# A change to a kernel

A Trainium2 kernel in raw Bass. Each change is traced through the code before it is run; then its result is given, and at the end why.

## The inputs

The reference program's inputs, by name, type and shape:

~~~text
r_dense_features: float32 [512, 128]
ids: int32 [512, 26]
tbl_0: float32 [1000, 128]
tbl_1: float32 [12500, 128]
tbl_2: float32 [1250, 128]
tbl_3: float32 [1000, 128]
tbl_4: float32 [1000, 128]
tbl_5: float32 [1000, 128]
tbl_6: float32 [125000, 128]
tbl_7: float32 [1000, 128]
tbl_8: float32 [1250, 128]
tbl_9: float32 [12500, 128]
tbl_10: float32 [1250, 128]
tbl_11: float32 [1000, 128]
tbl_12: float32 [12500, 128]
tbl_13: float32 [12500, 128]
tbl_14: float32 [12500, 128]
tbl_15: float32 [1000, 128]
tbl_16: float32 [12500, 128]
tbl_17: float32 [1000, 128]
tbl_18: float32 [1000, 128]
tbl_19: float32 [1000, 128]
tbl_20: float32 [12500, 128]
tbl_21: float32 [1000, 128]
tbl_22: float32 [1250, 128]
tbl_23: float32 [1250, 128]
tbl_24: float32 [1250, 128]
tbl_25: float32 [1250, 128]
W_top1: float32 [607, 512]
b_top1: float32 [512]
W_top2: float32 [512, 256]
b_top2: float32 [256]
W_top3: float32 [256, 1]
~~~

## The kernel

This version passes the check below.

~~~python
from contextlib import ExitStack
import concourse.bass as bass
from concourse import mybir
BATCH = 512
FEATURES = 26
DIM = 128
TILE = 128
TILES = BATCH // TILE
HIDDEN1 = 512
HIDDEN2 = 256
SLOT_PITCH = 32
ONEHOT_TABLES = [0, 3, 4, 5, 7, 11, 15, 17, 18, 19, 21]
ONEHOT_ROWS = 1000
ROW_CHUNKS = 8
ROW_PARTS = ONEHOT_ROWS // ROW_CHUNKS
ROW_PIECES = [(0, 112), (112, ROW_PARTS)]
TABLE_BUFFERS = 3
IDS_AHEAD = 3
SLOTS = FEATURES + 1
GATHERED_TABLES = [f for f in range(FEATURES) if f not in ONEHOT_TABLES]
N_ONEHOT = len(ONEHOT_TABLES)
N_GATHERED = len(GATHERED_TABLES)
DENSE_SLOT = N_ONEHOT
FIRST_GATHERED_SLOT = N_ONEHOT + 1
SLOT_FEATURE = ONEHOT_TABLES + [FEATURES] + GATHERED_TABLES
COLUMNS = SLOTS - 1
PAIR_CHUNKS = -(-COLUMNS // 4)
def dlrm_tower(nc, gather_ids, onehot_ids, spread, tables, dense_t, w_pairs, w_dense, small, w2, identity,
               out):
    F32, I32 = mybir.dt.float32, mybir.dt.int32
    F16, F32R = mybir.dt.float16, mybir.dt.float32r
    ALU, ACT = mybir.AluOpType, mybir.ActivationFunctionType
    BATCH_T = 4
    BATCHES = -(-N_GATHERED // BATCH_T)
    BATCH_SIZE = [min(BATCH_T, N_GATHERED - BATCH_T * b) for b in range(BATCHES)]
    GROUP = 4
    GROUPS = TILE // GROUP
    WARMING = 48
    CHUNKS1 = HIDDEN1 // 128
    CHUNKS2 = HIDDEN2 // 128
    BANK_BLOCKS = CHUNKS1 - 1
    ctx = ExitStack()
    with ctx:
        def sb(name, shape, dt=F32):
            return ctx.enter_context(nc.sbuf_tensor(name, shape, dt))
        def pb(name, shape):
            return ctx.enter_context(nc.psum_tensor(name, shape, F32))
        def sem(name):
            return ctx.enter_context(nc.semaphore(name))
        gather_idx = sb("gather_idx", [128, TILES, N_GATHERED], I32)
        rows = sb("rows", [128, 2, N_GATHERED, DIM])
        embT = sb("embT", [128, BATCH, SLOT_PITCH])
        pairs = sb("pairs", [128, 2, PAIR_CHUNKS, TILE])
        ident = sb("ident", [128, 128])
        ids_i = sb("ids_i", [N_ONEHOT + 1, BATCH], I32)
        ids_r = sb("ids_r", [N_ONEHOT + 1, BATCH], F32R)
        spread_f = sb("spread_f", [N_ONEHOT + 1, N_ONEHOT, ROW_PARTS])
        spread_r = sb("spread_r", [N_ONEHOT + 1, N_ONEHOT, ROW_PARTS], F32R)
        ids_h = sb("ids_h", [ROW_PARTS, N_ONEHOT, BATCH], F16)
        warmed = sb("warmed", [128, 128], F16)
        zeros = sb("zeros", [128, 128], F16)
        table = sb("table", [ROW_PARTS, TABLE_BUFFERS, ROW_CHUNKS, DIM])
        high = sb("high", [ROW_PARTS, 2, ROW_CHUNKS, DIM], F32R)
        low = sb("low", [ROW_PARTS, 2, ROW_CHUNKS, DIM], F32R)
        onehot = sb("onehot", [ROW_PARTS, 2, ROW_CHUNKS, BATCH], F32R)
        denseT = sb("denseT", [128, BATCH])
        wp = sb("wp", [128, PAIR_CHUNKS, HIDDEN1])
        wd = sb("wd", [128, 2, HIDDEN1])
        w2s = sb("w2s", [128, CHUNKS1, HIDDEN2])
        smalls = sb("smalls", [128, CHUNKS1 + 2 * CHUNKS2])
        b1s, b2s = smalls[:, 0:CHUNKS1], smalls[:, CHUNKS1:CHUNKS1 + CHUNKS2]
        w3s = smalls[:, CHUNKS1 + CHUNKS2:CHUNKS1 + 2 * CHUNKS2]
        h1 = sb("h1", [128, 2, CHUNKS1, TILE])
        h2 = sb("h2", [128, 2, CHUNKS2, TILE])
        y = sb("y", [1, BATCH])
        turned = [pb(f"turned{i}", [128, BATCH_T, TILE]) for i in range(2)]
        dots = pb("dots", [128, GROUPS, SLOT_PITCH])
        mlp = [[pb(f"mlp{s}_{i}", [128, 512]) for i in range(2)] for s in range(2)]
        half = BATCH // SLOT_PITCH
        relative = [mlp[1][i] for i in range(2)]
        selected = [dots[:, half * i:half * (i + 1), :].rearrange("p a b -> p (a b)") for i in range(2)]
        gather_ids_loaded = sem("gather_ids_loaded")
        ident_loaded = sem("ident_loaded")
        spread_loaded = sem("spread_loaded")
        onehot_ids_loaded = sem("onehot_ids_loaded")
        first_loaded = [sem(f"first_loaded{i}") for i in range(2)]
        table_loaded = [sem(f"table_loaded{i}") for i in range(TABLE_BUFFERS)]
        mlp_loaded = sem("mlp_loaded")
        dense_loaded = sem("dense_loaded")
        gathered = [[sem(f"gathered{i}_{b}") for b in range(BATCHES)] for i in range(2)]
        zeros_ready = sem("zeros_ready")
        ids_rounded = sem("ids_rounded")
        spread_rounded = sem("spread_rounded")
        ids_spread = sem("ids_spread")
        ids_relative = sem("ids_relative")
        high_ready = sem("high_ready")
        low_ready = sem("low_ready")
        onehot_ready = sem("onehot_ready")
        table_selected = sem("table_selected")
        table_placed = sem("table_placed")
        dense_placed = sem("dense_placed")
        weights_added = sem("weights_added")
        transposed = sem("transposed")
        batch_placed = [sem("batch_placed_act"), sem("batch_placed_dve")]
        pairs_zeroed = sem("pairs_zeroed")
        dots_done = sem("dots_done")
        dots_copied = [sem("dots_copied_act"), sem("dots_copied_dve")]
        layer1_done = sem("layer1_done")
        h1_ready = [sem("h1_ready_act"), sem("h1_ready_dve")]
        layer2_done = sem("layer2_done")
        h2_ready = [sem("h2_ready_act"), sem("h2_ready_dve")]
        layer3_done = sem("layer3_done")
        y_ready = sem("y_ready")
        stored = sem("stored")
        def parts(i):
            return [(0, ROW_CHUNKS // 2), (ROW_CHUNKS // 2, ROW_CHUNKS)] if i == 0 else [(0, ROW_CHUNKS)]
        def parts_before(i, chunk=0):
            return sum(len(parts(n)) for n in range(i)) + sum(first <= chunk for first, _ in parts(i))
        def parts_of(i):
            return sum(len(parts(n)) for n in range(i))
        def loads_of(i):
            return i // TABLE_BUFFERS + (i % TABLE_BUFFERS > 0)
        NAMES = {"T": "table", "D": "dots", "B": "batch", "P": "dense", "L": "layer1", "M": "layer2", "Y": "layer3"}
        STEPS = [(NAMES[w[0]], *map(int, w[1:].split("."))) for w in """
            T0 T1 B0.0 T2 B0.1 T3 T4 B0.2 T5 B0.3 T6 B1.0 T7 B1.1 T8 T9 B1.2 T10
            D0 P0 B1.3 L0 D1 B2.0 M0 P1 B2.1 Y0 L1 B2.2 M1 B2.3 Y1
            D2 P2 B3.0 B3.1 L2 B3.2 M2 B3.3 Y2
            D3 P3 L3 M3 Y3""".split()]
        def batch_no(t, b):
            return t * BATCHES + b
        def batch_placer(n):
            return 0 if n < 2 * BATCHES else n % 2
        def placed_by(engine, n):
            return sum(batch_placer(b) == engine for b in range(n))
        MLP_LOADS = [(smalls[:, :], small), (wd[:, :, :], w_dense), (w2s[:, :, :], w2)]
        MLP_LOADS += [(wp[:, c:last, :], w_pairs[:, c:last, :]) for c, last in ((0, 4), (4, PAIR_CHUNKS))]
        MLP_LOADED = 16 * len(MLP_LOADS)
        block = ctx.enter_context(nc.Block())
        @block.sync
        def _(sp):
            def load_rows(i, first, last, done):
                rows_of_part = tables[ONEHOT_TABLES[i]][:, :].rearrange("(p c) d -> p c d", c=ROW_CHUNKS)
                for a, b in ROW_PIECES:
                    sp.dma_start(table[a:b, i % TABLE_BUFFERS, first:last, :], rows_of_part[a:b, first:last, :]
                                 ).then_inc(done, 16)
            def load_table(i):
                if i >= TABLE_BUFFERS:
                    sp.wait_ge(low_ready, parts_of(i - TABLE_BUFFERS + 1))
                load_rows(i, 0, ROW_CHUNKS, table_loaded[i % TABLE_BUFFERS])
            def load_weights(n):
                dst, src = MLP_LOADS[n]
                sp.dma_start(dst, src).then_inc(mlp_loaded, 16)
            sp.dma_start(gather_idx[:, :, :], gather_ids).then_inc(gather_ids_loaded, 16)
            for n, (first, last) in enumerate(parts(0)):
                load_rows(0, first, last, first_loaded[n])
            load_table(1)
            load_table(2)
            sp.dma_start(ident[:, :], identity).then_inc(ident_loaded, 16)
            load_table(3)
            load_table(4)
            sp.dma_start(denseT[:, :], dense_t).then_inc(dense_loaded, 16)
            load_table(5)
            for n in range(len(MLP_LOADS)):
                load_table(6 + n)
                load_weights(n)
            sp.wait_ge(y_ready, TILES)
            sp.dma_start(out, y[0:1, :]).then_inc(stored, 16)
            sp.wait_ge(stored, 16)
        @block.gpsimd
        def _(pool):
            pool.wait_ge(gather_ids_loaded, 16)
            for t in range(TILES):
                for n in range(N_GATHERED):
                    b = n // BATCH_T
                    if t >= 2 and n % BATCH_T == 0:
                        pool.wait_ge(transposed, batch_no(t - 2, b) + 1)
                    pool.indirect_dma_start(
                        out=rows[:, t % 2, n, :], out_offset=None, in_=tables[GATHERED_TABLES[n]][:, :],
                        in_offset=bass.IndirectOffsetOnAxis(ap=gather_idx[:, t, n:n + 1], axis=0),
                    ).then_inc(gathered[t % 2][b], 16)
        def hidden(t, m):
            return mlp[t % 2][m // BANK_BLOCKS][:, (m % BANK_BLOCKS) * TILE:(m % BANK_BLOCKS + 1) * TILE]
        def place_batch(eng, copy, engine, t, b):
            eng.wait_ge(transposed, batch_no(t, b) + 1)
            n, s = BATCH_SIZE[b], FIRST_GATHERED_SLOT + BATCH_T * b
            bank = turned[batch_no(t, b) % 2]
            copy(embT[:, t * TILE:(t + 1) * TILE, s:s + n].rearrange("p b s -> p s b"),
                 bank[:, 0:n, :]).then_inc(batch_placed[engine], 1)
        def copy_dots(eng, copy, engine, t):
            eng.wait_ge(dots_done, t + 1)
            if t == 0:
                eng.wait_ge(pairs_zeroed, 1)
            if t >= 2:
                eng.wait_ge(layer1_done, 2 * (t - 1))
            for j in (2 * engine, 2 * engine + 1):
                block_of_j = dots[32 * j:32 * j + COLUMNS, :, 0:COLUMNS]
                for r in range(4):
                    chunks = -(-(COLUMNS - r) // 4)
                    last = copy(pairs[32 * r:32 * r + COLUMNS, t % 2, 0:chunks, GROUPS * j:GROUPS * (j + 1)],
                                block_of_j[:, :, r::4].rearrange("p g c -> p c g"))
            last.then_inc(dots_copied[engine], 1)
        @block.scalar
        def _(act):
            def copy(dst, src):
                return nc.scalar.copy(dst, src)
            def relate_ids(i):
                act.wait_ge(ids_spread, i + 1)
                nc.scalar.copy(ids_h[:, i, :], relative[i % 2][0:ROW_PARTS, :]).then_inc(ids_relative, 1)
            def split_high(i):
                for n, (first, last) in enumerate(parts(i)):
                    if i == 0:
                        act.wait_ge(first_loaded[n], 16 * len(ROW_PIECES))
                    else:
                        act.wait_ge(table_loaded[i % TABLE_BUFFERS], 16 * len(ROW_PIECES) * loads_of(i))
                    if i >= 2:
                        act.wait_ge(table_selected, i - 1)
                    nc.scalar.copy(high[:, i % 2, first:last, :], table[:, i % TABLE_BUFFERS, first:last, :]
                                   ).then_inc(high_ready, 1)
            def step(kind, t, i=0):
                if kind == "table":
                    if t + 2 < N_ONEHOT:
                        split_high(t + 2)
                    if t + IDS_AHEAD < N_ONEHOT:
                        relate_ids(t + IDS_AHEAD)
                    act.wait_ge(table_selected, t + 1)
                    nc.scalar.copy(embT[:, :, t], selected[t % 2]).then_inc(table_placed, 1)
                elif kind == "batch" and batch_placer(batch_no(t, i)) == 0:
                    place_batch(act, copy, 0, t, i)
                elif kind == "dots":
                    copy_dots(act, copy, 0, t)
                elif kind == "layer1":
                    if t == 0:
                        act.wait_ge(mlp_loaded, MLP_LOADED)
                    act.wait_ge(layer1_done, 2 * t + 1)
                    for m in range(BANK_BLOCKS):
                        last = nc.scalar.activation(h1[:, t % 2, m, :], hidden(t, m), ACT.Relu, bias=b1s[:, m:m + 1])
                    last.then_inc(h1_ready[0], 1)
                elif kind == "layer2":
                    act.wait_ge(layer2_done, CHUNKS2 * t + 1)
                    nc.scalar.activation(h2[:, t % 2, 0, :], mlp[t % 2][0][:, 0:TILE], ACT.Relu,
                                         bias=b2s[:, 0:1]).then_inc(h2_ready[0], 1)
            act.dma_start(ids_i[:, :], onehot_ids).then_inc(onehot_ids_loaded, 16)
            act.dma_start(spread_f[:, :, :], spread).then_inc(spread_loaded, 16)
            act.wait_ge(zeros_ready, 1)
            nc.scalar.activation(warmed[:, :], zeros[:, :], ACT.Identity)
            act.wait_ge(onehot_ids_loaded, 16)
            nc.scalar.copy(ids_r[:, :], ids_i[:, :]).then_inc(ids_rounded, 1)
            relate_ids(0)
            split_high(0)
            relate_ids(1)
            split_high(1)
            relate_ids(2)
            for s in STEPS:
                step(*s)
        @block.vector
        def _(dve):
            def copy(dst, src):
                return nc.vector.tensor_copy(dst, src)
            def make_onehot(i, first, last):
                if i >= 2:
                    dve.wait_ge(table_selected, i - 1)
                dve.wait_ge(ids_relative, i + 1)
                for c in range(first, last):
                    nc.vector.tensor_scalar(onehot[:, i % 2, c, :], ids_h[:, i, :], float(c),
                                            None, ALU.is_equal).then_inc(onehot_ready, 1)
            def split_low(i, first, last):
                dve.wait_ge(high_ready, parts_before(i, first))
                if i >= 2:
                    dve.wait_ge(table_selected, i - 1)
                nc.vector.tensor_tensor(low[:, i % 2, first:last, :], table[:, i % TABLE_BUFFERS, first:last, :],
                                        high[:, i % 2, first:last, :].bitcast(F32), ALU.subtract
                                        ).then_inc(low_ready, 1)
            def step(kind, t, i=0):
                if kind == "table":
                    if t + 1 < N_ONEHOT:
                        make_onehot(t + 1, 0, 2)
                        split_low(t + 1, 0, ROW_CHUNKS)
                        make_onehot(t + 1, 2, ROW_CHUNKS)
                    if t == 2:
                        dve.wait_ge(dense_loaded, 16)
                        nc.vector.tensor_copy(embT[:, :, DENSE_SLOT], denseT[:, :]).then_inc(dense_placed, 1)
                    if t + 1 == N_ONEHOT:
                        dve.wait_ge(mlp_loaded, MLP_LOADED)
                        nc.vector.tensor_tensor(wd[:, 0, :], wd[:, 0, :], wd[:, 1, :], ALU.add
                                                ).then_inc(weights_added, 1)
                elif kind == "batch" and batch_placer(batch_no(t, i)) == 1:
                    place_batch(dve, copy, 1, t, i)
                elif kind == "dots":
                    copy_dots(dve, copy, 1, t)
                elif kind == "layer1":
                    dve.wait_ge(layer1_done, 2 * (t + 1))
                    for m in range(BANK_BLOCKS, CHUNKS1):
                        last = nc.vector.tensor_scalar(h1[:, t % 2, m, :], hidden(t, m), b1s[:, m:m + 1], 0.0,
                                                       ALU.add, ALU.max)
                    last.then_inc(h1_ready[1], 1)
                elif kind == "layer2":
                    dve.wait_ge(layer2_done, CHUNKS2 * (t + 1))
                    nc.vector.tensor_scalar(h2[:, t % 2, 1, :], mlp[t % 2][1][:, 0:TILE], b2s[:, 1:2], 0.0,
                                            ALU.add, ALU.max).then_inc(h2_ready[1], 1)
                elif kind == "layer3":
                    dve.wait_ge(layer3_done, t + 1)
                    nc.vector.tensor_copy(y[0:1, t * TILE:(t + 1) * TILE], mlp[t % 2][0][0:1, 3 * TILE:4 * TILE]
                                          ).then_inc(y_ready, 1)
            nc.vector.memset(zeros[:, :], 0.0).then_inc(zeros_ready, 1)
            nc.vector.memset(pairs[:, :, :, :], 0.0).then_inc(pairs_zeroed, 1)
            dve.wait_ge(spread_loaded, 16)
            nc.vector.tensor_copy(spread_r[:, :, :], spread_f[:, :, :]).then_inc(spread_rounded, 1)
            for first, last in parts(0):
                make_onehot(0, first, last)
                split_low(0, first, last)
            for s in STEPS:
                step(*s)
        @block.tensor
        def _(pe):
            def cols(m):
                return slice(128 * m, 128 * (m + 1))
            def spread_ids(i):
                if i == 0:
                    pe.wait_ge(ids_rounded, 1)
                    pe.wait_ge(spread_rounded, 1)
                if i >= 2:
                    pe.wait_ge(ids_relative, i - 1)
                nc.tensor.matmul(relative[i % 2][0:ROW_PARTS, :], spread_r[:, i, :], ids_r[:, :], start=True, stop=True
                                 ).then_inc(ids_spread, 1)
            def step(kind, t, i=0):
                if kind == "table":
                    if t + IDS_AHEAD < N_ONEHOT:
                        spread_ids(t + IDS_AHEAD)
                    if t >= 2:
                        pe.wait_ge(table_placed, t - 1)
                    for c in range(ROW_CHUNKS):
                        pe.wait_ge(onehot_ready, t * ROW_CHUNKS + c + 1)
                        for part, ready in ((high, high_ready), (low, low_ready)):
                            if c in [first for first, _ in parts(t)]:
                                pe.wait_ge(ready, parts_before(t, c))
                            last = nc.tensor.matmul(selected[t % 2], part[:, t % 2, c, :], onehot[:, t % 2, c, :],
                                                    start=(part is high and c == 0),
                                                    stop=(part is low and c == ROW_CHUNKS - 1))
                    last.then_inc(table_selected, 1)
                elif kind == "batch":
                    n = batch_no(t, i)
                    if n == 0:
                        pe.wait_ge(ident_loaded, 16)
                    pe.wait_ge(gathered[t % 2][i], 16 * BATCH_SIZE[i] * (t // 2 + 1))
                    if n >= 2:
                        placer = batch_placer(n - 2)
                        pe.wait_ge(batch_placed[placer], placed_by(placer, n - 1))
                    for m in range(BATCH_SIZE[i]):
                        last = nc.tensor.transpose(turned[n % 2][:, m, :], rows[:, t % 2, BATCH_T * i + m, :],
                                                   ident[:, :])
                    last.then_inc(transposed, 1)
                elif kind == "dots":
                    for engine in range(2):
                        pe.wait_ge(batch_placed[engine], placed_by(engine, batch_no(t + 1, 0)))
                    if t == 0:
                        pe.wait_ge(table_placed, N_ONEHOT)
                        pe.wait_ge(dense_placed, 1)
                    if t >= 1:
                        for engine in range(2):
                            pe.wait_ge(dots_copied[engine], t)
                    for g in range(GROUPS):
                        for j in range(GROUP):
                            s = t * TILE + GROUPS * j + g
                            last = nc.tensor.matmul(dots[32 * j:32 * j + COLUMNS, g, 0:COLUMNS],
                                                    embT[:, s, 0:COLUMNS], embT[:, s, 1:SLOTS],
                                                    start=True, stop=True)
                    last.then_inc(dots_done, 1)
                elif kind == "dense":
                    if t == 0:
                        pe.wait_ge(mlp_loaded, MLP_LOADED)
                        pe.wait_ge(weights_added, 1)
                    if t >= 2:
                        pe.wait_ge(y_ready, t - 1)
                    for m in range(CHUNKS1):
                        nc.tensor.matmul(hidden(t, m), wd[:, 0, cols(m)], denseT[:, t * TILE:(t + 1) * TILE],
                                         start=(m % BANK_BLOCKS == 0), stop=False, skip_group_check=True)
                elif kind == "layer1":
                    for engine in range(2):
                        pe.wait_ge(dots_copied[engine], t + 1)
                    for m in range(CHUNKS1):
                        for c in range(PAIR_CHUNKS):
                            last = nc.tensor.matmul(hidden(t, m), wp[:, c, cols(m)], pairs[:, t % 2, c, :],
                                                    start=False, stop=(c == PAIR_CHUNKS - 1), skip_group_check=True)
                        if m >= BANK_BLOCKS - 1:
                            last.then_inc(layer1_done, 1)
                elif kind == "layer2":
                    pe.wait_ge(h1_ready[0], t + 1)
                    for m in range(CHUNKS2):
                        for c in range(CHUNKS1):
                            if m == 0 and c == BANK_BLOCKS:
                                pe.wait_ge(h1_ready[1], t + 1)
                            last = nc.tensor.matmul(mlp[t % 2][m][:, 0:TILE], w2s[:, c, 128 * m:128 * (m + 1)],
                                                    h1[:, t % 2, c, :], start=(c == 0), stop=(c == CHUNKS1 - 1))
                        last.then_inc(layer2_done, 1)
                elif kind == "layer3":
                    for c in range(CHUNKS2):
                        pe.wait_ge(h2_ready[c], t + 1)
                        last = nc.tensor.matmul(mlp[t % 2][0][0:1, 3 * TILE:4 * TILE], w3s[:, c:c + 1],
                                                h2[:, t % 2, c, :], start=(c == 0), stop=(c == CHUNKS2 - 1))
                    last.then_inc(layer3_done, 1)
            pe.wait_ge(zeros_ready, 1)
            for _ in range(WARMING):
                nc.tensor.matmul(mlp[0][0][:, 0:128], zeros[:, :], zeros[:, :], start=True, stop=True)
            for i in range(IDS_AHEAD):
                spread_ids(i)
            for s in STEPS:
                step(*s)
def pair_row(a, b):
    a, b = min(a, b), max(a, b)
    if b == FEATURES:
        return DIM + a
    return DIM + FEATURES + a * (2 * FEATURES - a - 1) // 2 + b - a - 1
def kernel(**inputs):
    import numpy as np
    import concourse.bacc as bacc
    from concourse.bass_utils import run_bass_kernel_spmd
    ids = np.asarray(inputs["ids"])
    w1 = np.asarray(inputs["W_top1"])
    place = np.full((128, PAIR_CHUNKS), w1.shape[0])
    for k in range(COLUMNS):
        for f in range(k + 1):
            row = pair_row(SLOT_FEATURE[f], SLOT_FEATURE[k + 1])
            place[32 * (k % 4) + f, k // 4] = row
    padded = np.concatenate([w1, np.zeros((1, HIDDEN1), w1.dtype)])
    spread = np.zeros((N_ONEHOT + 1, N_ONEHOT, ROW_PARTS), np.float32)
    for i in range(N_ONEHOT):
        spread[i, i, :] = 1.0
    spread[N_ONEHOT] = np.arange(0, -ONEHOT_ROWS, -ROW_CHUNKS)
    arrays = {
        "gather_ids": ids[:, GATHERED_TABLES].reshape(TILES, TILE, N_GATHERED).transpose(1, 0, 2),
        "onehot_ids": np.concatenate([ids[:, ONEHOT_TABLES].T, np.ones((1, BATCH), ids.dtype)]),
        "spread": spread,
        "dense_t": np.asarray(inputs["r_dense_features"]).T,
        "w_pairs": padded[place],
        "w_dense": np.stack([w1[0:DIM], w1[w1.shape[0] - DIM:]], axis=1),
        "small": np.concatenate([np.asarray(inputs[n]).reshape(-1, 128).T for n in ("b_top1", "b_top2", "W_top3")],
                                axis=1),
        "w2": np.asarray(inputs["W_top2"]).reshape(-1, 128, HIDDEN2).transpose(1, 0, 2),
        "identity": np.eye(128, dtype=np.float32),
    }
    arrays |= {f"tbl_{f}": np.asarray(inputs[f"tbl_{f}"]) for f in range(FEATURES)}
    arrays = {n: np.ascontiguousarray(a) for n, a in arrays.items()}
    nc = bacc.Bacc("TRN2", target_bir_lowering=False, num_devices=1)
    aps = {n: nc.dram_tensor(n, a.shape, mybir.dt.from_np(a.dtype), kind="ExternalInput").ap()
           for n, a in arrays.items()}
    out = nc.dram_tensor("out", (1, BATCH), mybir.dt.float32, kind="ExternalOutput").ap()
    dlrm_tower(nc, aps["gather_ids"], aps["onehot_ids"], aps["spread"],
               [aps[f"tbl_{f}"] for f in range(FEATURES)], aps["dense_t"], aps["w_pairs"], aps["w_dense"],
               aps["small"], aps["w2"], aps["identity"], out)
    r = run_bass_kernel_spmd(nc, [arrays], core_ids=[0])
    return r.results[0]["out"].reshape(BATCH, 1)
~~~

## The check

Each version is built for the chip and then run in the instruction-level simulator with its race detector on. The run must end, and the outputs must be finite and agree with the reference within bounds. A version can fail by a data race, a semaphore race, a deadlock, NaN or inf, wrong values, a read of memory that it has not written, or a refusal by the build. The simulator fills memory that was never written with NaN and refuses most reads of bytes that still belong to an earlier tile. The race detector takes semaphore waits and drains, with what follows from them, as order. Queue order serves between TensorE's matmuls and transposes, except in the row-tile case below; on another engine it does not order a compute instruction's write after an earlier compute instruction's read, whatever the distance. It also counts as data races, when nothing orders them, two engines on one PSUM bank and 32-partition quadrant, reads included; two matmuls from different row tiles of one tiling mode into one bank and quadrant; and two Pool instructions in which different Q7 cores both read or both write the same 16 partitions, the cores being counted from each operand's start partition. A wait on an engine's compute instruction covers its earlier compute instructions. Most reads of SBUF or PSUM bytes last written under another tensor's name are refused, padding included.

## Change 1, to the kernel above

~~~diff
--- before.py
+++ after.py
@@ -15,7 +15,8 @@
 ROW_PARTS = ONEHOT_ROWS // ROW_CHUNKS
 ROW_PIECES = [(0, 112), (112, ROW_PARTS)]
 TABLE_BUFFERS = 3
-IDS_AHEAD = 3
+ID_ROWS = 32
+IDS_AHEAD = 2
 SLOTS = FEATURES + 1
 GATHERED_TABLES = [f for f in range(FEATURES) if f not in ONEHOT_TABLES]
 N_ONEHOT = len(ONEHOT_TABLES)
@@ -52,10 +53,9 @@
         embT = sb("embT", [128, BATCH, SLOT_PITCH])
         pairs = sb("pairs", [128, 2, PAIR_CHUNKS, TILE])
         ident = sb("ident", [128, 128])
-        ids_i = sb("ids_i", [N_ONEHOT + 1, BATCH], I32)
-        ids_r = sb("ids_r", [N_ONEHOT + 1, BATCH], F32R)
-        spread_f = sb("spread_f", [N_ONEHOT + 1, N_ONEHOT, ROW_PARTS])
-        spread_r = sb("spread_r", [N_ONEHOT + 1, N_ONEHOT, ROW_PARTS], F32R)
+        ids_i = sb("ids_i", [ID_ROWS, BATCH], I32)
+        ids_f = sb("ids_f", [128, BATCH], F16)
+        spread_f = sb("spread_f", [128, N_ONEHOT, ROW_PARTS], F16)
         ids_h = sb("ids_h", [ROW_PARTS, N_ONEHOT, BATCH], F16)
         warmed = sb("warmed", [128, 128], F16)
         zeros = sb("zeros", [128, 128], F16)
@@ -89,8 +89,8 @@
         dense_loaded = sem("dense_loaded")
         gathered = [[sem(f"gathered{i}_{b}") for b in range(BATCHES)] for i in range(2)]
         zeros_ready = sem("zeros_ready")
-        ids_rounded = sem("ids_rounded")
-        spread_rounded = sem("spread_rounded")
+        ids_padded = sem("ids_padded")
+        ids_converted = sem("ids_converted")
         ids_spread = sem("ids_spread")
         ids_relative = sem("ids_relative")
         high_ready = sem("high_ready")
@@ -120,12 +120,13 @@
             return sum(len(parts(n)) for n in range(i))
         def loads_of(i):
             return i // TABLE_BUFFERS + (i % TABLE_BUFFERS > 0)
-        NAMES = {"T": "table", "D": "dots", "B": "batch", "P": "dense", "L": "layer1", "M": "layer2", "Y": "layer3"}
+        NAMES = {"T": "table", "D": "dots", "B": "batch", "P": "dense", "L": "layer1", "M": "layer2", "Y": "layer3",
+                 "X": "mixed"}
         STEPS = [(NAMES[w[0]], *map(int, w[1:].split("."))) for w in """
-            T0 T1 B0.0 T2 B0.1 T3 T4 B0.2 T5 B0.3 T6 B1.0 T7 B1.1 T8 T9 B1.2 T10
-            D0 P0 B1.3 L0 D1 B2.0 M0 P1 B2.1 Y0 L1 B2.2 M1 B2.3 Y1
-            D2 P2 B3.0 B3.1 L2 B3.2 M2 B3.3 Y2
-            D3 P3 L3 M3 Y3""".split()]
+            T0 T1 B0.0 T2 B0.1 T3 T4 B0.2 T5 B0.3 T6 B1.0 T7 B1.1 T8 B1.2 T9 B1.3 T10
+            D0 P0 B2.0 P1 B2.1 X0 B2.2 M0 B2.3 Y0
+            X1 P2 B3.0 B3.1 M1 B3.2 Y1 B3.3
+            X2 P3 M2 Y2 L3 M3 Y3""".split()]
         def batch_no(t, b):
             return t * BATCHES + b
         def batch_placer(n):
@@ -168,6 +169,7 @@
             sp.wait_ge(stored, 16)
         @block.gpsimd
         def _(pool):
+            nc.gpsimd.memset(pairs[:, :, :, :], 0.0).then_inc(pairs_zeroed, 1)
             pool.wait_ge(gather_ids_loaded, 16)
             for t in range(TILES):
                 for n in range(N_GATHERED):
@@ -180,25 +182,28 @@
                     ).then_inc(gathered[t % 2][b], 16)
         def hidden(t, m):
             return mlp[t % 2][m // BANK_BLOCKS][:, (m % BANK_BLOCKS) * TILE:(m % BANK_BLOCKS + 1) * TILE]
+        def layer2_out(t, m):
+            return mlp[t % 2][0][:, m * TILE:(m + 1) * TILE]
         def place_batch(eng, copy, engine, t, b):
             eng.wait_ge(transposed, batch_no(t, b) + 1)
             n, s = BATCH_SIZE[b], FIRST_GATHERED_SLOT + BATCH_T * b
             bank = turned[batch_no(t, b) % 2]
             copy(embT[:, t * TILE:(t + 1) * TILE, s:s + n].rearrange("p b s -> p s b"),
                  bank[:, 0:n, :]).then_inc(batch_placed[engine], 1)
-        def copy_dots(eng, copy, engine, t):
+        def copy_dots(eng, copy, engine, t, parts_of_tile):
             eng.wait_ge(dots_done, t + 1)
             if t == 0:
                 eng.wait_ge(pairs_zeroed, 1)
             if t >= 2:
-                eng.wait_ge(layer1_done, 2 * (t - 1))
-            for j in (2 * engine, 2 * engine + 1):
+                eng.wait_ge(layer1_done, CHUNKS1 * (t - 1))
+            for j in parts_of_tile:
                 block_of_j = dots[32 * j:32 * j + COLUMNS, :, 0:COLUMNS]
                 for r in range(4):
                     chunks = -(-(COLUMNS - r) // 4)
                     last = copy(pairs[32 * r:32 * r + COLUMNS, t % 2, 0:chunks, GROUPS * j:GROUPS * (j + 1)],
                                 block_of_j[:, :, r::4].rearrange("p g c -> p c g"))
-            last.then_inc(dots_copied[engine], 1)
+            if parts_of_tile[-1] == 2 * engine + 1:
+                last.then_inc(dots_copied[engine], 1)
         @block.scalar
         def _(act):
             def copy(dst, src):
@@ -218,38 +223,37 @@
                                    ).then_inc(high_ready, 1)
             def step(kind, t, i=0):
                 if kind == "table":
+                    if t + IDS_AHEAD < N_ONEHOT:
+                        relate_ids(t + IDS_AHEAD)
                     if t + 2 < N_ONEHOT:
                         split_high(t + 2)
-                    if t + IDS_AHEAD < N_ONEHOT:
-                        relate_ids(t + IDS_AHEAD)
                     act.wait_ge(table_selected, t + 1)
                     nc.scalar.copy(embT[:, :, t], selected[t % 2]).then_inc(table_placed, 1)
                 elif kind == "batch" and batch_placer(batch_no(t, i)) == 0:
                     place_batch(act, copy, 0, t, i)
                 elif kind == "dots":
-                    copy_dots(act, copy, 0, t)
-                elif kind == "layer1":
-                    if t == 0:
-                        act.wait_ge(mlp_loaded, MLP_LOADED)
-                    act.wait_ge(layer1_done, 2 * t + 1)
-                    for m in range(BANK_BLOCKS):
-                        last = nc.scalar.activation(h1[:, t % 2, m, :], hidden(t, m), ACT.Relu, bias=b1s[:, m:m + 1])
-                    last.then_inc(h1_ready[0], 1)
+                    copy_dots(act, copy, 0, t, (0, 1))
+                elif kind in ("mixed", "layer1"):
+                    for m in range(0, CHUNKS1, 2):
+                        act.wait_ge(layer1_done, CHUNKS1 * t + m + 1)
+                        nc.scalar.activation(h1[:, t % 2, m, :], hidden(t, m), ACT.Relu, bias=b1s[:, m:m + 1]
+                                             ).then_inc(h1_ready[0], 1)
+                    if kind == "mixed":
+                        copy_dots(act, copy, 0, t + 1, (0, 1))
                 elif kind == "layer2":
                     act.wait_ge(layer2_done, CHUNKS2 * t + 1)
-                    nc.scalar.activation(h2[:, t % 2, 0, :], mlp[t % 2][0][:, 0:TILE], ACT.Relu,
+                    nc.scalar.activation(h2[:, t % 2, 0, :], layer2_out(t, 0), ACT.Relu,
                                          bias=b2s[:, 0:1]).then_inc(h2_ready[0], 1)
             act.dma_start(ids_i[:, :], onehot_ids).then_inc(onehot_ids_loaded, 16)
-            act.dma_start(spread_f[:, :, :], spread).then_inc(spread_loaded, 16)
+            act.dma_start(spread_f[0:ID_ROWS, :, :], spread).then_inc(spread_loaded, 16)
             act.wait_ge(zeros_ready, 1)
             nc.scalar.activation(warmed[:, :], zeros[:, :], ACT.Identity)
             act.wait_ge(onehot_ids_loaded, 16)
-            nc.scalar.copy(ids_r[:, :], ids_i[:, :]).then_inc(ids_rounded, 1)
+            nc.scalar.copy(ids_f[0:ID_ROWS, :], ids_i[:, :]).then_inc(ids_converted, 1)
             relate_ids(0)
             split_high(0)
             relate_ids(1)
             split_high(1)
-            relate_ids(2)
             for s in STEPS:
                 step(*s)
         @block.vector
@@ -286,25 +290,26 @@
                 elif kind == "batch" and batch_placer(batch_no(t, i)) == 1:
                     place_batch(dve, copy, 1, t, i)
                 elif kind == "dots":
-                    copy_dots(dve, copy, 1, t)
-                elif kind == "layer1":
-                    dve.wait_ge(layer1_done, 2 * (t + 1))
-                    for m in range(BANK_BLOCKS, CHUNKS1):
-                        last = nc.vector.tensor_scalar(h1[:, t % 2, m, :], hidden(t, m), b1s[:, m:m + 1], 0.0,
-                                                       ALU.add, ALU.max)
-                    last.then_inc(h1_ready[1], 1)
+                    copy_dots(dve, copy, 1, t, (2, 3))
+                elif kind in ("mixed", "layer1"):
+                    for m in range(1, CHUNKS1, 2):
+                        dve.wait_ge(layer1_done, CHUNKS1 * t + m + 1)
+                        nc.vector.tensor_scalar(h1[:, t % 2, m, :], hidden(t, m), b1s[:, m:m + 1], 0.0,
+                                                ALU.add, ALU.max).then_inc(h1_ready[1], 1)
+                        if kind == "mixed":
+                            copy_dots(dve, copy, 1, t + 1, (2,) if m == 1 else (3,))
                 elif kind == "layer2":
                     dve.wait_ge(layer2_done, CHUNKS2 * (t + 1))
-                    nc.vector.tensor_scalar(h2[:, t % 2, 1, :], mlp[t % 2][1][:, 0:TILE], b2s[:, 1:2], 0.0,
+                    nc.vector.tensor_scalar(h2[:, t % 2, 1, :], layer2_out(t, 1), b2s[:, 1:2], 0.0,
                                             ALU.add, ALU.max).then_inc(h2_ready[1], 1)
                 elif kind == "layer3":
                     dve.wait_ge(layer3_done, t + 1)
                     nc.vector.tensor_copy(y[0:1, t * TILE:(t + 1) * TILE], mlp[t % 2][0][0:1, 3 * TILE:4 * TILE]
                                           ).then_inc(y_ready, 1)
             nc.vector.memset(zeros[:, :], 0.0).then_inc(zeros_ready, 1)
-            nc.vector.memset(pairs[:, :, :, :], 0.0).then_inc(pairs_zeroed, 1)
-            dve.wait_ge(spread_loaded, 16)
-            nc.vector.tensor_copy(spread_r[:, :, :], spread_f[:, :, :]).then_inc(spread_rounded, 1)
+            for first, last in ((ID_ROWS, 64), (64, 128)):
+                nc.vector.memset(ids_f[first:last, :], 0.0).then_inc(ids_padded, 1)
+                nc.vector.memset(spread_f[first:last, :, :], 0.0).then_inc(ids_padded, 1)
             for first, last in parts(0):
                 make_onehot(0, first, last)
                 split_low(0, first, last)
@@ -316,23 +321,52 @@
                 return slice(128 * m, 128 * (m + 1))
             def spread_ids(i):
                 if i == 0:
-                    pe.wait_ge(ids_rounded, 1)
-                    pe.wait_ge(spread_rounded, 1)
+                    pe.wait_ge(ids_padded, 4)
+                    pe.wait_ge(spread_loaded, 16)
+                    pe.wait_ge(ids_converted, 1)
                 if i >= 2:
                     pe.wait_ge(ids_relative, i - 1)
-                nc.tensor.matmul(relative[i % 2][0:ROW_PARTS, :], spread_r[:, i, :], ids_r[:, :], start=True, stop=True
+                nc.tensor.matmul(relative[i % 2][0:ROW_PARTS, :], spread_f[:, i, :], ids_f[:, :], start=True, stop=True
                                  ).then_inc(ids_spread, 1)
+            def wait_dots(t):
+                for engine in range(2):
+                    pe.wait_ge(batch_placed[engine], placed_by(engine, batch_no(t + 1, 0)))
+                if t == 0:
+                    pe.wait_ge(table_placed, N_ONEHOT)
+                    pe.wait_ge(dense_placed, 1)
+                if t >= 1:
+                    for engine in range(2):
+                        pe.wait_ge(dots_copied[engine], t)
+            def dots_of(t, first, after):
+                for g in range(first, after):
+                    for j in range(GROUP):
+                        s = t * TILE + GROUPS * j + g
+                        last = nc.tensor.matmul(dots[32 * j:32 * j + COLUMNS, g, 0:COLUMNS],
+                                                embT[:, s, 0:COLUMNS], embT[:, s, 1:SLOTS],
+                                                start=True, stop=True)
+                if after == GROUPS:
+                    last.then_inc(dots_done, 1)
+            def layer1_block(t, m, first, after):
+                for c in range(first, after):
+                    last = nc.tensor.matmul(hidden(t, m), wp[:, c, cols(m)], pairs[:, t % 2, c, :],
+                                            start=False, stop=(c == PAIR_CHUNKS - 1), skip_group_check=True)
+                if after == PAIR_CHUNKS:
+                    last.then_inc(layer1_done, 1)
             def step(kind, t, i=0):
                 if kind == "table":
                     if t + IDS_AHEAD < N_ONEHOT:
                         spread_ids(t + IDS_AHEAD)
                     if t >= 2:
                         pe.wait_ge(table_placed, t - 1)
-                    for c in range(ROW_CHUNKS):
-                        pe.wait_ge(onehot_ready, t * ROW_CHUNKS + c + 1)
-                        for part, ready in ((high, high_ready), (low, low_ready)):
-                            if c in [first for first, _ in parts(t)]:
-                                pe.wait_ge(ready, parts_before(t, c))
+                    for first, after in parts(t):
+                        order = [(part, c) for c in range(first, after) for part in (high, low)]
+                        if t == 0:
+                            order = [(part, c) for part in (high, low) for c in range(first, after)]
+                        for part, c in order:
+                            if c == first:
+                                pe.wait_ge(high_ready if part is high else low_ready, parts_before(t, c))
+                            if part is high:
+                                pe.wait_ge(onehot_ready, t * ROW_CHUNKS + c + 1)
                             last = nc.tensor.matmul(selected[t % 2], part[:, t % 2, c, :], onehot[:, t % 2, c, :],
                                                     start=(part is high and c == 0),
                                                     stop=(part is low and c == ROW_CHUNKS - 1))
@@ -350,21 +384,8 @@
                                                    ident[:, :])
                     last.then_inc(transposed, 1)
                 elif kind == "dots":
-                    for engine in range(2):
-                        pe.wait_ge(batch_placed[engine], placed_by(engine, batch_no(t + 1, 0)))
-                    if t == 0:
-                        pe.wait_ge(table_placed, N_ONEHOT)
-                        pe.wait_ge(dense_placed, 1)
-                    if t >= 1:
-                        for engine in range(2):
-                            pe.wait_ge(dots_copied[engine], t)
-                    for g in range(GROUPS):
-                        for j in range(GROUP):
-                            s = t * TILE + GROUPS * j + g
-                            last = nc.tensor.matmul(dots[32 * j:32 * j + COLUMNS, g, 0:COLUMNS],
-                                                    embT[:, s, 0:COLUMNS], embT[:, s, 1:SLOTS],
-                                                    start=True, stop=True)
-                    last.then_inc(dots_done, 1)
+                    wait_dots(t)
+                    dots_of(t, 0, GROUPS)
                 elif kind == "dense":
                     if t == 0:
                         pe.wait_ge(mlp_loaded, MLP_LOADED)
@@ -378,20 +399,28 @@
                     for engine in range(2):
                         pe.wait_ge(dots_copied[engine], t + 1)
                     for m in range(CHUNKS1):
-                        for c in range(PAIR_CHUNKS):
-                            last = nc.tensor.matmul(hidden(t, m), wp[:, c, cols(m)], pairs[:, t % 2, c, :],
-                                                    start=False, stop=(c == PAIR_CHUNKS - 1), skip_group_check=True)
-                        if m >= BANK_BLOCKS - 1:
-                            last.then_inc(layer1_done, 1)
+                        layer1_block(t, m, 0, PAIR_CHUNKS)
+                elif kind == "mixed":
+                    for engine in range(2):
+                        pe.wait_ge(dots_copied[engine], t + 1)
+                    wait_dots(t + 1)
+                    for m in range(CHUNKS1):
+                        layer1_block(t, m, 0, PAIR_CHUNKS // 2)
+                        if m < CHUNKS1 - 1:
+                            dots_of(t + 1, GROUPS * m // (CHUNKS1 - 1), GROUPS * (m + 1) // (CHUNKS1 - 1))
+                        layer1_block(t, m, PAIR_CHUNKS // 2, PAIR_CHUNKS)
                 elif kind == "layer2":
-                    pe.wait_ge(h1_ready[0], t + 1)
-                    for m in range(CHUNKS2):
-                        for c in range(CHUNKS1):
-                            if m == 0 and c == BANK_BLOCKS:
-                                pe.wait_ge(h1_ready[1], t + 1)
-                            last = nc.tensor.matmul(mlp[t % 2][m][:, 0:TILE], w2s[:, c, 128 * m:128 * (m + 1)],
-                                                    h1[:, t % 2, c, :], start=(c == 0), stop=(c == CHUNKS1 - 1))
-                        last.then_inc(layer2_done, 1)
+                    pe.wait_ge(h1_ready[0], 2 * t + 2)
+                    pe.wait_ge(h1_ready[1], 2 * t + 1)
+                    for c in range(CHUNKS1):
+                        if c == CHUNKS1 - 1:
+                            pe.wait_ge(h1_ready[1], 2 * t + 2)
+                        for m in range(CHUNKS2):
+                            last = nc.tensor.matmul(layer2_out(t, m), w2s[:, c, 128 * m:128 * (m + 1)],
+                                                    h1[:, t % 2, c, :], start=(c == 0 and m == 0),
+                                                    stop=(c == CHUNKS1 - 1), skip_group_check=True)
+                            if c == CHUNKS1 - 1:
+                                last.then_inc(layer2_done, 1)
                 elif kind == "layer3":
                     for c in range(CHUNKS2):
                         pe.wait_ge(h2_ready[c], t + 1)
@@ -422,13 +451,16 @@
             row = pair_row(SLOT_FEATURE[f], SLOT_FEATURE[k + 1])
             place[32 * (k % 4) + f, k // 4] = row
     padded = np.concatenate([w1, np.zeros((1, HIDDEN1), w1.dtype)])
-    spread = np.zeros((N_ONEHOT + 1, N_ONEHOT, ROW_PARTS), np.float32)
+    spread = np.zeros((ID_ROWS, N_ONEHOT, ROW_PARTS), np.float16)
     for i in range(N_ONEHOT):
         spread[i, i, :] = 1.0
     spread[N_ONEHOT] = np.arange(0, -ONEHOT_ROWS, -ROW_CHUNKS)
+    onehot_ids = np.zeros((ID_ROWS, BATCH), ids.dtype)
+    onehot_ids[0:N_ONEHOT] = ids[:, ONEHOT_TABLES].T
+    onehot_ids[N_ONEHOT] = 1
     arrays = {
         "gather_ids": ids[:, GATHERED_TABLES].reshape(TILES, TILE, N_GATHERED).transpose(1, 0, 2),
-        "onehot_ids": np.concatenate([ids[:, ONEHOT_TABLES].T, np.ones((1, BATCH), ids.dtype)]),
+        "onehot_ids": onehot_ids,
         "spread": spread,
         "dense_t": np.asarray(inputs["r_dense_features"]).T,
         "w_pairs": padded[place],
~~~

### Trace

1. The diff, in order.
- Constants: `ID_ROWS = 32`; `IDS_AHEAD` 3 to 2.
- Buffers: `ids_r`, `spread_r` removed; `ids_f`, `spread_f` become 128-partition F16; `ids_i` gets 32 rows.
- Semaphores: `ids_rounded`, `spread_rounded` become `ids_padded`, `ids_converted`.
- `STEPS`: new kind "mixed" (X), new order.
- Pool: zeroes `pairs`, which DVE did before.
- `layer2_out`: both layer-2 blocks in `mlp[t % 2][0]`.
- `copy_dots`: takes a list of parts; `layer1_done` counted by `CHUNKS1`.
- ACT: relates ids before splitting; layer 1 takes m = 0, 2; its `mlp_loaded` wait goes.
- DVE: layer 1 takes m = 1, 3; pads `ids_f`, `spread_f`.
- PE: helpers `wait_dots`, `dots_of`, `layer1_block`; new order in T0; "mixed"; layer 2 loops c outside m.
- Host: padded `spread` and `onehot_ids`.

2. Who writes the new F16 operands? ACT copies `ids_i` into rows 0 to 31 of `ids_f`. The DMA fills rows 0 to 31 of `spread_f`. DVE clears rows 32 to 63 and 64 to 127 of both, four increments. `spread_ids(0)` waits `ids_padded` 4, `spread_loaded` 16 and `ids_converted` 1. All 128 rows are written. Ids below 1000 and offsets down to -992 are integers within 2048, exact in fp16, and PSUM accumulates fp32. The padding rows add zero products. Closed.

3. Does `IDS_AHEAD` 2 stall? PE issues `spread_ids(0)`, `(1)`, then T0 calls `spread_ids(2)`, which waits `ids_relative` 1. ACT gives that in `relate_ids(0)`, and `relate_ids(1)` needs `ids_spread` 2, already issued. In step T0, `relate_ids(2)` waits `ids_spread` 3. At T8 index 10 is handled, the last. `make_onehot(t + 1)` needs `ids_relative` t + 2, supplied by then. No cycle.

4. T0 order on PE: for (0, 4), four high, then four low, then the same for (4, 8). High at c = 0 starts, low at c = 7 stops. High waits `parts_before(0, 0)` = 1 and `onehot_ready` c + 1; low waits `low_ready` 1. DVE emits onehots 0 to 3, low, onehots 4 to 7, low. The waits match.

5. `pairs`: Pool's memset increments `pairs_zeroed`, and both copiers wait for it at t = 0. Pool is not gated by anything first. Closed.

6. Mixed counts. X0 on PE waits `dots_copied` 1 on each engine, then `wait_dots(1)`, which needs tile 1's batches; these were placed before T10. Dots ranges are 0 to 10, 10 to 21, 21 to 32, so `after == GROUPS` at m = 2 and `dots_done` reaches 2. DVE's m = 1 trip reads quadrant 2 after `dots_done` 2, then waits `layer1_done` 4, which PE reaches without DVE's help. X1's `copy_dots(2)` waits `layer1_done` 4, already reached. No deadlock. ACT's dropped `mlp_loaded` wait is implied by `layer1_done`, since PE waits `mlp_loaded` in P0.

7. Which banks does layer 1 use? `BANK_BLOCKS = CHUNKS1 - 1` is still 3, and `hidden` is unchanged:
`mlp[t % 2][m // BANK_BLOCKS][:, (m % BANK_BLOCKS) * TILE:...]`.
So m = 0, 1, 2 lie in `mlp[0][0]` for t = 0, at columns 0, 128, 256, and m = 3 lies in `mlp[0][1]`. Each tensor is 512 fp32, one 2 KiB bank, over all four quadrants.

8. When may a reader start? Before, `if m >= BANK_BLOCKS - 1: last.then_inc(layer1_done, 1)` gave the first increment only after m = 2, when PE was done with the first bank. Now `layer1_block` increments after every m. In X0, m = 0 ends with `layer1_done` = 1. ACT's line `act.wait_ge(layer1_done, CHUNKS1 * t + m + 1)` passes at 1, and ACT reads `hidden(0, 0)` from `mlp[0][0]`.

9. Does something hold PE back from that bank? After m = 0, PE runs `layer1_block(0, 1, 0, PAIR_CHUNKS // 2)`, writing columns 128 to 255 of the same `mlp[0][0]`, in all four quadrants. Between the two calls stands no wait: `wait_dots` came before the loop, and `dots_of` and `layer1_block` contain none. PE first waits `h1_ready` in layer 2. Thus ACT's read at m = 0 and PE's writes at m = 1 and m = 2 have no order. The Trainium skill's PSUM page says that two engines on one bank and quadrant collide even at disjoint columns, and that the bank, not the address, must be guarded.

10. Other readers: after `layer1_done` 2, DVE reads `hidden(0, 1)` from that bank while PE writes m = 2, and ACT's m = 0 read has no order against it either. The same holds in X1, X2 and L3.

11. Layer 2: the start flag only at c = 0, m = 0 clears the bank's bits, so m = 1 overwrites at c = 0 and then adds; the values are right. But `layer2_done` is incremented after (c = 3, m = 0), and ACT then reads `layer2_out(t, 0)` in `mlp[t % 2][0]` while the matmul for m = 1 writes that bank. ACT and DVE also read it side by side. Layer 3 starts into the same bank after `h2_ready[0]` alone, with DVE perhaps still reading `layer2_out(t, 1)`. These are further cases of the same kind.

12. Weighing: the id path, the counts and the accumulation flags close. The bank sharing in step 9 has no ordering wait on any schedule, and X0 is met before any layer 2. The forecast is a PSUM bank conflict, reported as a data race between PE's layer-1 writes and ACT's read of `mlp[0][0]`.

Verdict before the run: it fails with a data race (chance of passing: 3 in 100).

### Result

The version failed with a data race.

~~~text
PsumBankConflict: PSUM bank conflict (core 0): Activation READ(mlp0_0) and the earlier PE WRITE(mlp0_0) both use PSUM bank 4, partitions 0-31, and nothing orders them: the earlier instruction is PE instruction #459 and engine Activation is only synchronized with PE instructions through #456.
Prior Instruction I-1340 :  PE Matmult out=[dt.float32@mlp0_0_set+128:[[512, 128], [1, 128]]] in=[dt.float32@pairs_set+256:[[1792, 128], [1, 128]], dt.float32@wp_set+1152:[[3584, 128], [1, 128]]] start_tensor_calc=False stop_tensor_calc=False tile_size=(128, 128) tile_position=(0, 0) 
Current Instruction I-401 : ACT Activation wait:S[layer1_done]>=1 out=[dt.float32@h1_set:[[1024, 128], [1, 128]]] in=[dt.float32@mlp0_0_set:[[512, 128], [1, 128]], dt.float32@smalls_set:[[8, 128], [1, 1]], 1, 0] func=ActivationFunctionType.Relu  update:S[h1_ready_act]++1
~~~

## Trying a fix

Step 9 found this: ACT I-401 passes layer1_done>=1 and reads mlp0_0, bank 4, unordered against PE #459, the m = 1, c = 2 matmul. The lines named in steps 10 and 11 need the same cure: each reader gets its own finished bank.

~~~diff
--- before.py
+++ after.py
@@ -40,5 +40,5 @@
     CHUNKS1 = HIDDEN1 // 128
     CHUNKS2 = HIDDEN2 // 128
-    BANK_BLOCKS = CHUNKS1 - 1
+    BANK_BLOCKS = CHUNKS1 // 2
     ctx = ExitStack()
     with ctx:
@@ -184,5 +184,5 @@
             return mlp[t % 2][m // BANK_BLOCKS][:, (m % BANK_BLOCKS) * TILE:(m % BANK_BLOCKS + 1) * TILE]
         def layer2_out(t, m):
-            return mlp[t % 2][0][:, m * TILE:(m + 1) * TILE]
+            return mlp[t % 2][m][:, 0:TILE]
         def place_batch(eng, copy, engine, t, b):
             eng.wait_ge(transposed, batch_no(t, b) + 1)
@@ -235,6 +235,6 @@
                     copy_dots(act, copy, 0, t, (0, 1))
                 elif kind in ("mixed", "layer1"):
-                    for m in range(0, CHUNKS1, 2):
-                        act.wait_ge(layer1_done, CHUNKS1 * t + m + 1)
+                    for m in range(BANK_BLOCKS):
+                        act.wait_ge(layer1_done, CHUNKS1 * t + BANK_BLOCKS)
                         nc.scalar.activation(h1[:, t % 2, m, :], hidden(t, m), ACT.Relu, bias=b1s[:, m:m + 1]
                                              ).then_inc(h1_ready[0], 1)
@@ -293,10 +293,10 @@
                     copy_dots(dve, copy, 1, t, (2, 3))
                 elif kind in ("mixed", "layer1"):
-                    for m in range(1, CHUNKS1, 2):
-                        dve.wait_ge(layer1_done, CHUNKS1 * t + m + 1)
+                    for m in range(BANK_BLOCKS, CHUNKS1):
+                        dve.wait_ge(layer1_done, CHUNKS1 * (t + 1))
                         nc.vector.tensor_scalar(h1[:, t % 2, m, :], hidden(t, m), b1s[:, m:m + 1], 0.0,
                                                 ALU.add, ALU.max).then_inc(h1_ready[1], 1)
                         if kind == "mixed":
-                            copy_dots(dve, copy, 1, t + 1, (2,) if m == 1 else (3,))
+                            copy_dots(dve, copy, 1, t + 1, (2,) if m == BANK_BLOCKS else (3,))
                 elif kind == "layer2":
                     dve.wait_ge(layer2_done, CHUNKS2 * (t + 1))
@@ -412,11 +412,9 @@
                 elif kind == "layer2":
                     pe.wait_ge(h1_ready[0], 2 * t + 2)
-                    pe.wait_ge(h1_ready[1], 2 * t + 1)
+                    pe.wait_ge(h1_ready[1], 2 * t + 2)
                     for c in range(CHUNKS1):
-                        if c == CHUNKS1 - 1:
-                            pe.wait_ge(h1_ready[1], 2 * t + 2)
                         for m in range(CHUNKS2):
                             last = nc.tensor.matmul(layer2_out(t, m), w2s[:, c, 128 * m:128 * (m + 1)],
-                                                    h1[:, t % 2, c, :], start=(c == 0 and m == 0),
+                                                    h1[:, t % 2, c, :], start=(c == 0),
                                                     stop=(c == CHUNKS1 - 1), skip_group_check=True)
                             if c == CHUNKS1 - 1:
~~~

Blocks 0 and 1 fill the first bank, which ACT reads after two increments; blocks 2 and 3 fill the second, which DVE reads after four. Layer 2 waits for both readers, then gives each engine its own bank, cleared by its own start at c = 0. Dense starts move to m = 0 and 2. Each engine still gives two h1_ready increments per tile, and no cycle appears. A fault in the later steps, never yet run, is the remaining risk. Chance of passing: 90 in 100.

The patched version passed the check.

The run confirms that the patched version ends with right values and no reported race through X2, L3 and layer 3; no chip ran it. The patch cures the fault. It gives up the even and odd split, the start after each block, the shared bank for layer 2 and layer 2's start before DVE's last layer-1 block. DVE's copy of quadrant 2 in a mixed step now also waits for all four blocks. No hunk was tested alone.

## Why change 1 failed

The deciding rule, in the check and in the Trainium skill's PSUM page, is one bank and quadrant for one engine at a time, whatever the columns. Before the change, the first `layer1_done` increment came only after m = 2, and m = 3 went to the other bank, which DVE alone read. By that page a chip is harmed too: an overlap raises `PSUM_COLLISION` and can spoil reads. A chip run: not run.

The trace in hindsight. Steps 7 to 9 decided it: three blocks in one bank, an increment per block, and no wait before m = 1.

The further cases of steps 10 and 11 were not reached by the failing run, and the patched version lacks them: ACT reads only the first bank in layers 1 and 2, DVE the second.

The patched version leaves the padded fp16 ids, the `IDS_AHEAD` of 2, the T0 order and Pool's memset of `pairs` unchanged, so its pass settles for the check the doubts that steps 2 to 5 closed.

To carry over. When a change signals each block of a PSUM result separately, map the blocks to banks and check that every later write to the bank and quadrants that an early reader opens waits for that reader, and that two engines reading them are ordered too; disjoint columns do not help.
